# A change to a kernel

A Trainium2 kernel in raw Bass. Each change is traced through the code before it is run; then its result is given, and at the end why.

## The inputs

From the reference program:

~~~python
kernel_name = 'mk_prb_d1_jaxref_r4_6e888b'
~~~

The reference program's inputs, by name, type and shape:

~~~text
L0_attn_x: float32 [8, 1024, 256]
L0_attn_Wq: float32 [256, 256]
L0_attn_bq: float32 [256]
L0_attn_Wk: float32 [256, 256]
L0_attn_bk: float32 [256]
L0_attn_Wv: float32 [256, 256]
L0_attn_bv: float32 [256]
L0_attn_Wo: float32 [256, 256]
L0_attn_bo: float32 [256]
L0_ffn_Wg: float32 [256, 8]
L0_ffn_W1: float32 [8, 256, 352]
L0_ffn_W2: float32 [8, 256, 352]
L0_ffn_W3: float32 [8, 352, 256]
L0_ffn_Ws1: float32 [256, 704]
L0_ffn_Ws2: float32 [256, 704]
L0_ffn_Ws3: float32 [704, 256]
~~~

## The kernel

This version passes the check below. Parts that the changes do not touch are left out, as marked.

~~~python
from contextlib import ExitStack
import numpy as np
import concourse.bass as bass
from concourse import mybir
F32 = mybir.dt.float32
F32R = mybir.dt.float32r
I32 = mybir.dt.int32
ALU = mybir.AluOpType
ACT = mybir.ActivationFunctionType
AX = mybir.AxisListType
P = 128
NB, S, D = 8, 1024, 256
N = NB * S
NH, HD = 16, 16
NE, HE = 8, 352
HC = ((0, 128), (128, 128), (256, 96))
GT = 512
NG = N // GT
NT = N // P
BT = 256
NBLK = (2 * N - NE) // BT + NE
NSLOT = NBLK * BT
NCMP = N // BT
NPAIR = NB * NH // 2
NUP = 3 * NBLK
RAW = 4 * HE + 3 * D
W2_AT, W3_AT = 2 * HE, 4 * HE
PIECES = ((0, W2_AT), (W2_AT, W3_AT), (W3_AT, RAW))
SCALE = float(HD) ** -0.5
EPS = 1e-5
AHEAD = 64
FIRST = 5
# ... lines 33 to 42 stand in the diff
SCAT_AT = 26
SEMS = (
    "c_ident c_bor c_wq c_wk c_wv c_w c_ali c_one c_pad c_r x0 x1 x2 x3 xn0 xn1 xn2 qh0 qh1 ql0 ql1 vs0 vs1 op0 op1 op2 op3 md0 md1 mx0 mx1 "
    "vst asd sdw asb ox0 ox1 zero wd xg0 xg1 sc0 sc1 wb0 wb1 wb2 xs0 xs1 xs2 xs3 yr0 yr1 xr0 xr1 oro ga0 ga1 ga2 ga3 res "
    "xt qkmm vmm mxmm smm pv rtmm sct gmm up down sdn "
    "wsplh woh xh qkh vev exp acc1 rte wsh sch sg hh yev och "
    "wspll bq wol st ag ve norm xl qkl mxred m16 mtr rcp rt rtm rtd rtw rts rtp rtc wslv scl hf hl ocl s1 gf fin "
    "nhalf rstd lgc vad pad vcp ones zmem mng mnh mnl nrm wslp xb ya"
).split()
class Turn:
    def __init__(self, e, sem):
        self.e, self.sem, self.seen = e, sem, {}
    def wait_ge(self, name, value):
        if value > self.seen.get(name, 0):
            self.seen[name] = value
            self.e.wait_ge(self.sem[name], value)
class Order:
    def run(self):
# ... lines 61 to 63 left out
        for half in range(2):
            self.norm(0, half)
        self.split_weights()
        self.columns(0)
        self.stats(1, 0)
        self.stats(1, 1)
        self.split_wo()
        self.pad(0)
        self.stats(2, 0)
        for half in range(2):
            self.norm(1, half)
        self.stats(2, 1)
        n = 0
        rows0 = 0
        for g in range(NG):
            if g + 3 < NG:
                self.stats(g + 3, 0)
            if g + 2 < NG:
                self.norm(g + 2, 0)
            if 0 < g and g + 1 < NG:
                self.columns(g + 1)
# ... lines 85 to 91 stand in the diff
                    self.project_v(g, o - 4)
                if o == 4 and g == 0:
                    self.columns(1)
                if o == 1 and g + 2 < NG:
                    self.norm(g + 2, 1)
                if o == 3 and g + 3 < NG:
# ... lines 98 to 107 stand in the diff
            if rows0 == 1:
                self.place_rows(0)
            if rows0 or n >= 36:
                rows0 += 1
                if rows0 == 1:
                    self.max_rows(0)
            for r in range(4):
# ... lines 115 to 121 stand in the diff
                self.gather_weights(s // 8 - NPAIR + 5)
                self.load_slots(s // 8 - NPAIR + 5)
            if s == 8 * NPAIR - 8:
                self.load_slots(3)
            if s >= 8 * NPAIR - 8 and s % 8 in (2, 4, 6):
                self.split_block(0, s % 8 // 2 - 1)
        self.slot_columns(0)
        for s in range(8 * NPAIR, 8 * NPAIR + 2):
            n = self.attention(s, n)
        self.block_up(0, 0)
        self.split_block(1, 0)
        for b in range(NBLK):
            if b:
                self.block_up(b, 0)
            if b < NBLK - 1:
                self.slot_columns(b + 1)
            self.block_up(b, 1)
            if b == 0:
                self.heads(NPAIR - 1, 1)
# ... lines 141 to 149 left out
            if b < 2:
                self.heads(NPAIR - 1, b + 2)
# ... lines 152 to 162 left out
        for g in range(NG + 1):
            if 0 < g < NG:
# ... lines 165 to 167 left out
            if g < NG:
                self.shared_up(g, 0, 1)
                self.o_columns(g)
                self.shared_up(g, 0, 2)
            if 1 <= g < NG:
                self.load_res(g)
                for j in range(4):
                    self.gather_rows(g, j)
            if g < NG:
                if g + 1 < NG:
                    self.load_o(g + 1)
                self.shared_up(g, 1, 0)
                if g + 1 < NG:
                    self.group_columns(g + 1)
                self.shared_up(g, 1, 1)
                self.shared_up(g, 1, 2)
                if g + 2 < NG:
                    self.load_rows(g + 2)
        self.end()
# ... lines 187 to 195 stand in the diff
                elif c == "u":
                    if n < 32 * NPAIR:
# ... lines 198 to 213 stand in the diff
        if s % 2 and s // 2 < NBLK:
            self.clear_slots(s // 2, 32 * r + 4 * kc)
        g, half = divmod(r - SCAT_AT, 2)
        if 0 <= g < NG and kc % 2:
            self.scatter_rows(g, 4 * half + kc // 2, 32 * r + 4 * kc)
        if kc == 3 and half == 0 and 0 <= g + 1 < NG:
            self.load_group(g + 1)
        if r % 8 in (3, 5) and r < NPAIR - 8:
            if kc == 1:
                self.load_v(r // 8 + 1, r % 8 // 4)
            elif kc == 7:
                self.spread_v(r // 8 + 1, r % 8 // 4)
        if s % 4 == 3:
            self.route(s // 4)
        return n
    def next_pair(self, r):
        if r >= 1:
            self.heads(r - 1, 0)
# ... lines 232 to 238 stand in the diff
    def begin(self): pass
    def stats(self, g, half): pass
    def split_weights(self): pass
    def norm(self, g, half): pass
    def columns(self, g): pass
    def split_wo(self): pass
    def pad(self, i): pass
    def ones_rows(self): pass
    def project_qk(self, g, o): pass
    def project_v(self, g, j): pass
    def store_qk(self, g): pass
    def finish_v(self, g): pass
    def max_unit(self, n, bank=None): pass
    def max_rows(self, r): pass
    def place_rows(self, r): pass
    def load_v(self, b, f): pass
    def spread_v(self, b, f): pass
    def load_pair(self, r, i): pass
    def begin_heads(self): pass
    def scores(self, r, kc, hh, half): pass
    def values(self, r, kc, v): pass
# ... lines 260 to 274 left out
    def load_res(self, g): pass
    def shared_up(self, g, x, hc): pass
    def shared_down(self, g): pass
    def gather_rows(self, g, j): pass
    def o_columns(self, g): pass
    def end(self): pass
class Ring(Order):
    def __init__(self):
        self.turns = []
        self.run()
    def max_unit(self, n, bank=None):
        if bank is None:
            self.turns.append(("max", n))
    def route(self, i):
        if i == 15:
            self.turns += [("count", 0), ("count", 1)]
    def bank(self, what, i):
# ... lines 292 to 297 stand in the diff
    ctx = ExitStack()
    with ctx:
        sem = {n: ctx.enter_context(nc.semaphore("s_" + n)) for n in SEMS}
        def sbuf(stack, name, shape, dt=F32):
            return stack.enter_context(nc.sbuf_tensor(name, shape, dt))
        def dram(name, shape):
            return nc.dram_tensor(name, shape, F32).ap()
        ps = ctx.enter_context(nc.psum_tensor("ps", [P, 8, 512], F32))
        Xn = dram("Xn", [N, D])
        QKh = dram("QKh", [2 * D, N])
        QKl = dram("QKl", [2 * D, N])
        Vd = dram("Vd", [N, D])
        Alid = dram("Alid", [2, NH, 2, S])
        Oned = dram("Oned", [4, 4 * S])
        Wd = dram("Wd", [(NE + 2) * P, RAW])
        Xs = dram("Xs", [NSLOT, D])
        Ys = dram("Ys", [NSLOT, D])
        OTd = dram("OTd", [NPAIR, P, GT])
# ... lines 316 to 327 left out
        bor = sbuf(ctx, "bor", [P, D])
        Lg = sbuf(ctx, "Lg", [P, NT, NE])
        prob = sbuf(ctx, "prob", [P, 2, NT])
        slot = sbuf(ctx, "slot", [P, 2, NT], I32)
        widx = sbuf(ctx, "widx", [P, NBLK], I32)
        vst = sbuf(ctx, "vst", [P, 4, D])
        mx = sbuf(ctx, "mx", [P, 2, 2, 8, 2])
        m16 = sbuf(ctx, "m16", [P, 2, 2, 8])
        mneg = sbuf(ctx, "mneg", [P, 2, 2, 2, 8])
        mT = sbuf(ctx, "mT", [P, 2, 32])
        xr = sbuf(ctx, "xr", [P, 2, 4, D])
        OPS = sbuf(ctx, "OPS", [P, 12 * S], F32R)
        QO = OPS[:, 0:4 * S].rearrange("p (k n) -> p k n", k=4)
        KO = OPS[:, 4 * S:8 * S].rearrange("p (k n) -> p k n", k=4)
        VB = sbuf(ctx, "VB", [P, 8 * S])
        vb = VB[:, :].rearrange("p (b c n) -> p b c n", b=2, c=8)
        A = ExitStack()
# ... lines 345 to 353 stand in the diff
        mv = sbuf(A, "mv", [P, 2, 4, 2])
        veps = sbuf(A, "veps", [P, 2, 4])
        rstd = sbuf(A, "rstd", [P, 2, 4])
        xn = sbuf(A, "xn", [P, 3, 4, D])
# ... lines 358 to 363 stand in the diff
        pta = sbuf(B, "pta", [P, NPT // 2, S])
        WRb = [sbuf(B, f"WR{i}", [P, RAW]) for i in range(3)]
        WB0 = sbuf(B, "WB0", [P, 2 * RAW], F32R)
        accs = sbuf(B, "accs", [P, 2, GT])
        asum = sbuf(B, "asum", [P, GT])
        sq = sbuf(B, "sq", [P, HD])
        mone = sbuf(B, "mone", [P, HD])
        sbuf(B, "spare", [P, 2 * S - 3 * GT - 2 * HD])
        ptb = sbuf(B, "ptb", [P, NPT // 2, S])
        zero = sbuf(B, "zero", [P, D])
        rt = {n: sbuf(B, "r_" + n, [P, NT, NE]) for n in ("eq", "o1", "o2", "t", "pa", "pb")}
        rt["rk"] = rt["eq"]
        rs = {n: sbuf(B, "r_" + n, [P, NT]) for n in ("m1", "m2", "r", "s")}
        cnt = {n: sbuf(B, "r_" + n, [P, NE]) for n in ("nb", "ia", "ib", "base")}
        cmpn = rt["t"][:, :, :].rearrange("p n e -> p (n e)")[:, 0:NE * NCMP].rearrange("p (e j) -> p e j", e=NE)
        cmpb = sbuf(B, "cmpb", [P, NBLK, NE])
        bex = sbuf(B, "bex", [P, NBLK])
# ... lines 381 to 388 left out
        WB = [sbuf(C, "WB0c", [P, 2 * RAW], F32R)]
# ... lines 390 to 392 left out
        CH = OPS[:, 8192:10240].rearrange("p (b c n) -> p b c n", b=2, c=2)
        CL = OPS[:, 10240:12288].rearrange("p (b c n) -> p b c n", b=2, c=2)
# ... lines 395 to 403 left out
        ring = Ring()
# ... lines 405 to 409 left out
        def over_tiles(a):
            return a.rearrange("p (u e) -> p u e", u=1).broadcast_to([P, NT, NE])
        def over_experts(a):
            return a.rearrange("p (n u) -> p n u", u=1).broadcast_to([P, NT, NE])
        def projections_over(w):
            w.wait_ge("lgc", NG)
            w.wait_ge("vmm", 4 * NG)
            w.wait_ge("wol", 1)
            for k in range(2):
                w.wait_ge(f"qh{k}", 16 * NG // 2)
                w.wait_ge(f"ql{k}", 16 * NG // 2)
                w.wait_ge(f"vs{k}", 16 * NG // 2)
            for k in range(3):
                w.wait_ge(f"xn{k}", 16 * len(range(k, NG, 3)))
        def attention_over(w):
            for k in range(2):
                w.wait_ge(f"ox{k}", 16 * NPAIR // 2)
            w.wait_ge("acc1", NPAIR)
            w.wait_ge("vcp", 2 * NB)
        class Tensor(Order):
            def __init__(self, e):
                self.e, self.w = e, Turn(e, sem)
            def mm(self, o, l, r, start, stop):
                return self.e.matmul(o, l, r, start=start, stop=stop)
            def mm3(self, o, ks, start=True, stop=True):
                n = 3 * len(ks)
                i = 0
                for lh, ll, rh, rl in ks:
                    for l, r in ((ll, rh), (lh, rl), (lh, rh)):
                        last = self.mm(o, l, r, start and i == 0, stop and i == n - 1)
                        i += 1
                return last
            def turn(self, o, in_):
# ... lines 443 to 456 stand in the diff
                if i >= 3 and o < 4:
                    self.w.wait_ge("qkh", 4 * g + o + 1)
                    self.w.wait_ge("qkl", 4 * g + o + 1)
                elif i >= 3:
                    self.w.wait_ge("vev", 4 * g + o - 3)
                return 4 + i % 3
            def project_qk(self, g, o):
                k, c0 = g % 2, (o % 2) * P
                self.w.wait_ge("xh", g + 1)
                self.w.wait_ge("xl", g + 1)
                self.w.wait_ge("wspll", 3)
                bank = self.project_bank(8 * g + o)
                self.mm3(ps[:, bank, :], [(Wqk["h"][:, o // 2, c, c0:c0 + P], Wqk["l"][:, o // 2, c, c0:c0 + P],
# ... lines 470 to 476 stand in the diff
            def ring_bank(self, what, i):
                at = ring.turns.index((what, i))
                if at >= 4:
                    was, j = ring.turns[at - 4]
                    if was == "max":
                        self.w.wait_ge("mxred", j + 1)
# ... lines 483 to 501 stand in the diff
                k, h0, n = r % 4, 64 * hh, 32 * r + 4 * kc + 2 * hh + half
                self.w.wait_ge(f"op{k}", 256 * (r // 4 + 1))
                self.w.wait_ge(f"mx{r % 2}", 32 * (r // 2 + 1))
# ... lines 505 to 510 stand in the diff
            def values(self, r, kc, v):
                b, j = divmod(r, NH // 2)
                for c in range(kc, kc + 2):
                    at = slice(max(CUTS[v] - GT * (c - kc), 0), min(CUTS[v + 1] - GT * (c - kc), GT))
                    if at.start >= at.stop:
                        continue
                    n = 16 * r + 2 * c
                    self.w.wait_ge("exp", 2 * n + 4)
# ... lines 519 to 526 stand in the diff
                            done = self.mm(ps[32 * g4:32 * g4 + 32, 3, at],
                                           vb[:, b % 2, c, 32 * (2 * j + hh):32 * (2 * j + hh) + 32],
                                           pt(n + hh)[:, half * GT:(half + 1) * GT][:, at], c == 0 and v == 0,
                                           c == 7 and v == 2)
                    if at.stop == GT:
                        done.then_inc(sem["pv"], 1)
            def route(self, i):
                if i != 15:
                    return
                flat = rt["eq"][:, :, :].rearrange("p n e -> p (n e)")
                self.w.wait_ge("rtm", 1)
                self.w.wait_ge("c_r", 32)
                self.w.wait_ge("ones", 1)
                b0 = self.ring_bank("count", 0)
                self.mm(ps[:, b0, :], tri[:, :], flat, True, True)
                b1 = self.ring_bank("count", 1)
                self.mm(ps[:, b1, :], onesm[:, :], flat, True, True).then_inc(sem["rtmm"], 1)
            def slot_columns(self, b):
                k = b % 2
                self.w.wait_ge(f"xs{b % 4}", 16 * (b // 4 + 1))
                if b < 2:
                    self.w.wait_ge("exp", 32 * NPAIR)
                self.w.wait_ge("sch", b - 1)
                self.w.wait_ge("scl", b - 1)
                for c in range(2):
                    for j in range(2):
                        q = self.turn(ps[:, k, (2 * c + j) * P:(2 * c + j + 1) * P], xslot(b)[:, j, c * P:(c + 1) * P])
                q.then_inc(sem["sct"], 1)
            def operands(self, xh, xl, wt, at, hn):
                return [(wt[:, at + c * HE:at + c * HE + hn], wt[:, RAW + at + c * HE:RAW + at + c * HE + hn],
                         xh[:, c, :], xl[:, c, :]) for c in range(2)]
            def block_up(self, b, hc):
                h0, hn = HC[hc]
                n = 3 * b + hc
                bank, wt = 2 + n % 4, WB[b % 3]
                xh, xl = CH[:, b % 2, :, 0:BT], CL[:, b % 2, :, 0:BT]
# ... lines 563 to 566 left out
                if n < 4:
                    self.w.wait_ge("exp", 32 * NPAIR)
                    self.w.wait_ge("acc1", NPAIR)
                    self.w.wait_ge("mxred", 32 * NPAIR)
                self.w.wait_ge("hf", n - 3)
                self.mm3(ps[0:hn, bank, 0:BT], self.operands(xh, xl, wt, h0, hn))
                self.mm3(ps[0:hn, bank, BT:2 * BT], self.operands(xh, xl, wt, W2_AT + h0, hn)).then_inc(sem["up"], 1)
            def block_down(self, b):
                bank, wt = 6 + b % 2, WB[b % 3]
                self.w.wait_ge("wslv", 2 * b + 2)
                if b < 2:
                    self.w.wait_ge("mxred", 32 * NPAIR)
                self.w.wait_ge("yev", b - 1)
                for j in range(2):
                    ks = []
                    for hc in range(3):
                        n, hn, a = 3 * b + hc, HC[hc][1], W3_AT + hc * D
                        self.w.wait_ge("hh", n + 1)
# ... lines 585 to 587 left out
                    q = self.mm3(ps[:, bank, j * D:(j + 1) * D], ks)
                q.then_inc(sem["down"], 1)
            def group_columns(self, g):
# ... lines 591 to 596 left out
                for c in range(2):
                    for j in range(4):
                        q = self.turn(ps[:, c, j * P:(j + 1) * P], xr[:, b % 2, j, c * P:(c + 1) * P])
                q.then_inc(sem["sct"], 1)
            def shared_up(self, g, x, hc):
# ... lines 602 to 611 left out
                self.mm3(ps[0:hn, banks[0], :], self.operands(CH[:, k, :, :], CL[:, k, :, :], wt, h0, hn)
                         ).then_inc(sem["gmm"], 1)
                self.w.wait_ge("hf", n - 1)
                self.mm3(ps[0:hn, banks[1], :], self.operands(CH[:, k, :, :], CL[:, k, :, :], wt, W2_AT + h0, hn)
                         ).then_inc(sem["up"], 1)
            def shared_down(self, g):
# ... lines 618 to 622 left out
                for j in range(4):
                    col = slice(j * P, (j + 1) * P)
                    self.mm3(ps[:, 6 + j // 2, (j % 2) * D:(j % 2) * D + D],
                             [(OH[:, c, col], OL[:, c, col], WoH[:, c, :], WoL[:, c, :]) for c in range(2)],
                             j % 2 == 0, False)
                for j in range(4):
                    col = slice(j * P, (j + 1) * P)
                    ks = []
                    for x in range(2):
                        wt = WB[(NBLK + x) % 3]
                        for hc in range(3):
                            n, hn, a = up_index(g, x, hc), HC[hc][1], W3_AT + hc * D
                            self.w.wait_ge("hh", n + 1)
# ... lines 636 to 638 left out
                    self.mm3(ps[:, 6 + j // 2, (j % 2) * D:(j % 2) * D + D], ks, False, j % 2 == 1
                             ).then_inc(sem["sdn"], 1)
        class Scalar(Order):
            def __init__(self, e):
                self.e, self.w = e, Turn(e, sem)
            def begin(self):
                e = self.e
                e.dma_start(Wst[:, 0, :, :], rows(t["Wq"])).then_inc(sem["c_wq"], 16)
                e.dma_start(Wst[:, 1, :, :], rows(t["Wk"])).then_inc(sem["c_wk"], 16)
                e.dma_start(Wvst[:, :, 0:D], rows(t["Wv"])).then_inc(sem["c_wv"], 16)
                e.dma_start(Wvst[:, :, D:D + NE], rows(t["Wg"])).then_inc(sem["c_wv"], 16)
            def split_weights(self):
                e = self.e
                self.w.wait_ge("c_wq", 16)
                e.activation(Wqk["h"][:, 0, :, :], Wst[:, 0, :, :], ACT.Copy, scale=SCALE).then_inc(sem["wsplh"], 1)
                self.w.wait_ge("c_wk", 16)
                e.copy(Wqk["h"][:, 1, :, :], Wst[:, 1, :, :]).then_inc(sem["wsplh"], 1)
                self.w.wait_ge("c_wv", 32)
                e.copy(Wv["h"][:, :, :], Wvst[:, :, :]).then_inc(sem["wsplh"], 1)
            def split_wo(self):
# ... lines 659 to 668 stand in the diff
                self.w.wait_ge("wol", 1)
                self.w.wait_ge(f"qh{k}", 16 * (g // 2))
                self.w.wait_ge(f"ql{k}", 16 * (g // 2))
                self.w.wait_ge("qkmm", 4 * g + o + 1)
# ... lines 673 to 686 stand in the diff
            def values(self, r, kc, v):
                if kc == 6 and v == 2:
                    projections_over(self.w)
                    self.w.wait_ge(f"ox{r % 2}", 16 * (r // 2))
                    self.w.wait_ge("pv", 8 * (r + 1))
                    self.e.copy(accs[:, r % 2, :], ps[:, 3, :]).then_inc(sem["acc1"], 1)
            def route(self, i):
                if i == 11:
                    self.w.wait_ge("rtd", 1)
                    self.e.activation(rs["s"][:, :], rs["s"][:, :], ACT.Exp).then_inc(sem["rte"], 1)
            def split_block(self, b, i):
                if b > NBLK + 1:
                    return
                lo, hi = PIECES[i]
                self.w.wait_ge(f"wb{b % 3}", 16 * (b // 3 + 1))
                self.w.wait_ge("down", b - 2)
                if b in (1, 2):
                    self.w.wait_ge("acc1", NPAIR)
                    self.w.wait_ge("zero", 16 * NBLK)
                    self.w.wait_ge("wd", 80 * (NE + 2))
                self.e.copy(WB[b % 3][:, lo:hi], WR[b % 3][:, lo:hi]).then_inc(sem["wsh"], 1)
            def slot_columns(self, b):
# ... lines 709 to 711 left out
                self.e.copy(CH[:, k, :, 0:BT], ps[:, k, :].rearrange("p (c n) -> p c n", c=2)).then_inc(sem["sch"], 1)
            def block_up(self, b, hc):
                hn, n = HC[hc][1], 3 * b + hc
                s, k, bank = n % 8, n % 4, 2 + n % 4
                self.w.wait_ge("hf", n - 3)
                self.w.wait_ge("up", n + 1)
                self.e.activation(sgq[0:hn, k, :], ps[0:hn, bank, 0:BT], ACT.Silu).then_inc(sem["sg"], 1)
# ... lines 719 to 722 left out
                self.e.copy(HH[0:hn, s, 0:BT], hfq[0:hn, k, :]).then_inc(sem["hh"], 1)
            def block_down(self, b):
                k, bank = b % 2, 6 + b % 2
                self.w.wait_ge(f"yr{k}", 16 * (b // 2))
                self.w.wait_ge("down", b + 1)
                self.e.copy(yr[:, k, 0:2, :].rearrange("p j d -> p (j d)"), ps[:, bank, :]).then_inc(sem["yev"], 1)
            def group_columns(self, g):
# ... lines 730 to 732 left out
                self.e.copy(CH[:, b % 2, :, :], ps[:, 0:2, :]).then_inc(sem["sch"], 1)
            def o_columns(self, g):
                self.w.wait_ge("sdn", 4 * g)
                self.w.wait_ge("oro", 32 * (g + 1))
                self.e.copy(OH[:, :, :], orow[:, :, :]).then_inc(sem["och"], 1)
            def shared_up(self, g, x, hc):
# ... lines 739 to 742 left out
                self.e.activation(sg[0:hn, k, :], ps[0:hn, 2 + 2 * (n % 2), :], ACT.Silu).then_inc(sem["sg"], 1)
# ... lines 744 to 748 left out
                self.e.copy(HH[0:hn, s, :], hf[0:hn, k, :]).then_inc(sem["hh"], 1)
        class Vector(Order):
# ... lines 751 to 753 left out
            def stats(self, g, half):
                e, k = self.e, g % 2
                self.w.wait_ge(f"x{g % 4}", 16 * (g // 4 + 1))
                for j in (2 * half, 2 * half + 1):
                    q = e.bn_stats(stats[:, k, j, :], xt[:, g % 4, j, :])
                q.then_inc(sem["st"], 1)
                if half:
# ... lines 761 to 766 left out
            def split_weights(self):
# ... lines 768 to 773 left out
                                ALU.subtract).then_inc(sem["wspll"], 1)
                self.w.wait_ge("wsplh", 3)
                e.tensor_tensor(Wv["l"][:, :, :], Wvst[:, :, :], Wv["h"][:, :, :].bitcast(F32),
                                ALU.subtract).then_inc(sem["wspll"], 1)
            def split_wo(self):
                e = self.e
                self.w.wait_ge("c_w", 64)
                e.tensor_scalar(bqk[:, 0:2], bqk[:, 0:2], SCALE, None, ALU.mult).then_inc(sem["bq"], 1)
                self.w.wait_ge("woh", 1)
                e.tensor_tensor(WoL[:, :, :], Wost, WoH[:, :, :].bitcast(F32), ALU.subtract).then_inc(sem["wol"], 1)
            def norm(self, g, half):
                k, n = g % 2, g % 3
                self.w.wait_ge("rstd", g + 1)
                self.w.wait_ge("xt", g - 2)
                self.w.wait_ge(f"xn{n}", 16 * (g // 3))
                for j in (2 * half, 2 * half + 1):
                    q = self.e.tensor_scalar(xn[:, n, j, :], xt[:, g % 4, j, :], mv[:, k, j, 0:1],
# ... lines 791 to 800 stand in the diff
                self.w.wait_ge("bq", 1)
                self.w.wait_ge(f"ql{k}", 16 * (g // 2))
                self.w.wait_ge("qkh", 4 * g + o + 1)
                self.e.scalar_tensor_tensor(qkL[:, k, o, :], ps[:, bank, :], bqk[:, o:o + 1],
# ... lines 805 to 814 stand in the diff
                    self.w.wait_ge("mxmm", n + 1)
                    self.e.reduce_max(mx[:, r % 2, hh, i, :], ps[:, bank - 1:bank + 1, :], AX.X).then_inc(sem["mxred"], 2)
                if u == 31:
                    self.w.wait_ge("mxred", n + 1)
                    self.w.wait_ge("mnl", r - 1)
                    self.e.tensor_reduce(m16[:, r % 2, :, :], mx[:, r % 2, :, :, :], AX.X, ALU.max).then_inc(sem["m16"], 1)
            def max_rows(self, r):
                self.w.wait_ge("mnl", r + 1)
                self.w.wait_ge(f"md{r % 2}", 16 * (r // 2))
                self.e.transpose(mT[:, r % 2, :], mneg[:, r % 2, :, :, :].rearrange("p h l i -> p (h l i)")
                                 ).then_inc(sem["mtr"], 1)
            def route(self, i):
                next(self.routing, None)
            def chain(self, q):
                q.then_inc(sem["rt"], 1)
                self.done = self.w.seen.get("rt", 0) + 1
                self.w.wait_ge("rt", self.done)
# ... lines 832 to 842 left out
            def route_tokens(self):
                e, w, chain = self.e, self.w, self.chain
                projections_over(w)
# ... lines 846 to 864 left out
                b0 = ps[:, ring.bank("count", 0), :].rearrange("p (n e) -> p n e", e=NE)
                b1 = ps[:, ring.bank("count", 1), :].rearrange("p (n e) -> p n e", e=NE)
# ... lines 867 to 881 left out
                chain(e.tensor_tensor(cmpn[:, :, :], total.rearrange("p (e u) -> p e u", u=1).broadcast_to([P, NE, NCMP]),
                                      crow[:, 8:8 + NCMP].rearrange("p (u j) -> p u j", u=1).broadcast_to([P, NE, NCMP]),
# ... lines 884 to 891 left out
                while sh < NE:
                    chain(e.tensor_copy(ib[:, 0:sh], ia[:, 0:sh]))
                    yield
                    chain(e.tensor_tensor(ib[:, sh:NE], ia[:, sh:NE], ia[:, 0:NE - sh], ALU.add))
# ... lines 896 to 900 left out
                chain(e.tensor_tensor(
                    cmpb[:, :, :],
                    crow[:, 8 + NCMP:8 + NCMP + NBLK].rearrange("p (b u) -> p b u", u=1).broadcast_to([P, NBLK, NE]),
                    ia[:, :].rearrange("p (u e) -> p u e", u=1).broadcast_to([P, NBLK, NE]), ALU.is_ge))
# ... lines 905 to 907 left out
                chain(e.tensor_scalar(bex[:, :], bex[:, :], float(NE - 1), float(P), ALU.min, ALU.mult))
# ... lines 909 to 933 left out
            def slot_columns(self, b):
# ... lines 935 to 937 left out
                self.e.tensor_tensor(CL[:, k, :, 0:BT], ps[:, k, :].rearrange("p (c n) -> p c n", c=2),
                                     CH[:, k, :, 0:BT].bitcast(F32), ALU.subtract).then_inc(sem["scl"], 1)
            def block_up(self, b, hc):
                e = self.e
                hn, n = HC[hc][1], 3 * b + hc
                s, k, bank = n % 8, n % 4, 2 + n % 4
                self.w.wait_ge("hh", n - 3)
                self.w.wait_ge("hl", n - 3)
                self.w.wait_ge("sg", n + 1)
                e.tensor_tensor(hfq[0:hn, k, :], ps[0:hn, bank, BT:2 * BT], sgq[0:hn, k, :], ALU.mult
# ... lines 948 to 950 left out
                self.w.wait_ge("hh", n + 1)
                e.tensor_tensor(HL[0:hn, s, 0:BT], hfq[0:hn, k, :], HH[0:hn, s, 0:BT].bitcast(F32),
                                ALU.subtract).then_inc(sem["hl"], 1)
            def group_columns(self, g):
# ... lines 955 to 957 left out
                self.e.tensor_tensor(CL[:, b % 2, :, :], ps[:, 0:2, :], CH[:, b % 2, :, :].bitcast(F32),
# ... lines 959 to 964 left out
            def shared_up(self, g, x, hc):
# ... lines 966 to 968 left out
                self.w.wait_ge("hh", max(n - 1, NUP))
# ... lines 970 to 972 left out
                e.tensor_tensor(hf[0:hn, k, :], ps[0:hn, 3 + 2 * (n % 2), :], sg[0:hn, k, :], ALU.mult
                                ).then_inc(sem["hf"], 1)
                self.w.wait_ge("hh", n + 1)
                e.tensor_tensor(HL[0:hn, s, :], hf[0:hn, k, :], HH[0:hn, s, :].bitcast(F32),
                                ALU.subtract).then_inc(sem["hl"], 1)
            def shared_down(self, g):
# ... lines 979 to 981 left out
                for j in range(4):
# ... lines 983 to 985 left out
                    e.scalar_tensor_tensor(yr[:, k, j, :], gath[:, j, 0, :], prob[:, 0, i:i + 1],
                                           ps[:, 6 + j // 2, (j % 2) * D:(j % 2) * D + D], ALU.mult, ALU.add
# ... lines 988 to 991 left out
                if g == NG - 1:
# ... lines 993 to 1001 left out
        class Pool(Order):
# ... lines 1003 to 1015 left out
            def stats(self, g, half):
                if half:
# ... lines 1018 to 1021 left out
            def pad(self, i):
                if i >= NPAD:
                    return
                self.w.wait_ge("rstd", min(i + 2, NG))
                self.e.memset(vb.rearrange("p b c (h d) -> p (b c) h d", d=32)[:, 2 * i:2 * i + 2, :, HD:32], 1.0
                              ).then_inc(sem["pad"], 1)
            def finish_v(self, g):
                e, k = self.e, g % 2
                self.w.wait_ge("vad", g)
                self.w.wait_ge("vev", 4 * g + 4)
                e.tensor_copy(Lg[:, 4 * g:4 * g + 4, :], vs[:, k, :, D:D + NE]).then_inc(sem["lgc"], 1)
                self.w.wait_ge("c_w", 64)
                e.tensor_tensor(vs[:, k, :, 0:D], vs[:, k, :, 0:D],
                                bvr[:, :].rearrange("p (u d) -> p u d", u=1).broadcast_to([P, 4, D]), ALU.add
                                ).then_inc(sem["vad"], 1)
# ... lines 1037 to 1048 left out
            def begin_heads(self):
                e = self.e
                projections_over(self.w)
                e.dma_start(tri[:, :], t["c_tri"]).then_inc(sem["c_r"], 16)
                e.dma_start(crow[:, :], t["c_row"]).then_inc(sem["c_r"], 16)
                e.memset(onesm[:, :], 1.0).then_inc(sem["ones"], 1)
                e.memset(mone[:, :], -1.0).then_inc(sem["ones"], 1)
                e.memset(zero[:, :], 0.0).then_inc(sem["zmem"], 1)
            def max_unit(self, n, bank=None):
                e = self.e
                r, u = divmod(n, 32)
                k2 = r % 2
                if u == 31:
                    self.w.wait_ge("m16", r + 1)
                    e.tensor_scalar(m16[:, k2, :, :], m16[:, k2, :, :], -1.0, None, ALU.mult).then_inc(sem["mng"], 1)
                    self.w.wait_ge("mtr", r - 1)
                    self.w.wait_ge("mng", r + 1)
                    e.tensor_copy(mneg[:, k2, :, 0, :].bitcast(F32R), m16[:, k2, :, :]).then_inc(sem["mnh"], 1)
                    self.w.wait_ge("mnh", r + 1)
                    e.tensor_tensor(mneg[:, k2, :, 1, :], m16[:, k2, :, :], mneg[:, k2, :, 0, :], ALU.subtract
                                    ).then_inc(sem["mnl"], 1)
# ... lines 1070 to 1079 left out
            def pack_expert(self, x):
                e = self.e
                if x < NE:
                    w1, w2, w3 = t["W1"][x], t["W2"][x], t["W3"][x]
                else:
                    a = (x - NE) * HE
# ... lines 1086 to 1105 left out
            def scatter_rows(self, g, i, n):
# ... lines 1107 to 1111 left out
                j, c = divmod(i, 2)
# ... lines 1113 to 1115 left out
            def gather_weights(self, b):
                k = b % 3
                if b < NBLK:
                    self.w.wait_ge("rtw", 1)
                    self.w.wait_ge("wd", 80 * (NE + 2))
# ... lines 1121 to 1125 left out
                else:
                    e0 = (NE + b - NBLK) * P
# ... lines 1128 to 1153 left out
            def shared_down(self, g):
# ... lines 1155 to 1160 left out
                if g < NG - 1:
# ... lines 1162 to 1164 left out
        class Sync(Order):
# ... lines 1166 to 1170 left out
            def begin(self):
# ... lines 1172 to 1180 left out
                e.dma_start(bvr[:, :], t["bv"].rearrange("(a n) -> a n", a=1).broadcast_to([P, D])
# ... lines 1182 to 1186 left out
            def norm(self, g, half):
                if half:
                    self.w.wait_ge("norm", 2 * g + 2)
                    self.e.dma_start(xn_v[g], xn[:, g % 3, :, :]).then_inc(sem[f"xn{g % 3}"], 16)
                    if g + 4 < NG:
                        self.load_x(g + 4)
            def store_qk(self, g):
                k = g % 2
                at = slice(g * GT, (g + 1) * GT)
                self.w.wait_ge("qkh", 4 * g + 4)
                self.e.dma_start(QKh.rearrange("(o p) n -> p o n", p=P)[:, :, at], qkH[:, k, :, :].bitcast(F32)
                                 ).then_inc(sem[f"qh{k}"], 16)
                self.w.wait_ge("qkl", 4 * g + 4)
                self.e.dma_start(QKl.rearrange("(o p) n -> p o n", p=P)[:, :, at], qkL[:, k, :, :].bitcast(F32)
                                 ).then_inc(sem[f"ql{k}"], 16)
            def finish_v(self, g):
                k = g % 2
                self.w.wait_ge("vad", g + 1)
                self.e.dma_start(v_v[g], vs[:, k, :, 0:D]).then_inc(sem[f"vs{k}"], 16)
            def load_pair(self, r, i):
                b, j = divmod(r, NH // 2)
                k = r % 4
                at = slice(b * S, (b + 1) * S)
# ... lines 1210 to 1214 left out
                for f in range(2):
                    self.w.wait_ge(f"qh{f}", 16 * (b + 1))
                    self.w.wait_ge(f"ql{f}", 16 * (b + 1))
# ... lines 1218 to 1232 left out
            def place_rows(self, r):
                self.w.wait_ge(f"md{r % 2}", 16 * (r // 2 + 1))
                for hh in range(2):
                    self.e.dma_start(QO[64 * hh + 52:64 * hh + 54, r % 4, :].bitcast(F32),
                                     Md[r % 2, 16 * P * hh:16 * P * (hh + 1)].rearrange("(l n) -> l n", l=2)
                                     ).then_inc(sem[f"mx{r % 2}"], 16)
            def heads(self, r, i):
# ... lines 1240 to 1245 left out
                elif i == 1:
# ... lines 1247 to 1249 left out
                elif i == 2:
# ... lines 1251 to 1257 left out
            def load_slots(self, b):
                self.w.wait_ge("zero", 16 * NBLK)
                for k in range(2):
                    self.w.wait_ge(f"sc{k}", 64 * NG)
# ... lines 1262 to 1277 left out
            def load_res(self, g):
                self.w.wait_ge("acc1", NPAIR)
                self.w.wait_ge("ya", g)
                self.e.dma_start(xres, x_v[g]).then_inc(sem["res"], 16)
            def shared_down(self, g):
                k = g % 2
                if g < NG - 1:
# ... lines 1285 to 1290 left out
            def end(self):
                self.w.wait_ge("yr0", 16 * ((NBLK + 1) // 2 + NG // 2))
                self.w.wait_ge("yr1", 16 * (NBLK // 2 + NG // 2 + 3))
# ... lines 1294 to 1309 left out
def constants():
    slopes = (1.0 / 2.0 ** (np.arange(NH, dtype=np.float32) / NH)).astype(np.float32)
    k = np.arange(S, dtype=np.float32) - (S - 1)
# ... lines 1313 to 1319 left out
    return {"c_ident": np.eye(P, dtype=np.float32), "c_one": np.ones((4, 4 * S), np.float32), "c_alibi": alibi, "c_tri": tri, "c_row": row}
_NAMES = {"L0_attn_x": "x", "L0_attn_Wq": "Wq", "L0_attn_bq": "bq", "L0_attn_Wk": "Wk", "L0_attn_bk": "bk",
          "L0_attn_Wv": "Wv", "L0_attn_bv": "bv", "L0_attn_Wo": "Wo", "L0_attn_bo": "bo", "L0_ffn_Wg": "Wg",
          "L0_ffn_W1": "W1", "L0_ffn_W2": "W2", "L0_ffn_W3": "W3", "L0_ffn_Ws1": "Ws1", "L0_ffn_Ws2": "Ws2",
          "L0_ffn_Ws3": "Ws3"}
def kernel(**inputs):
# ... lines 1326 to 1334 left out
    out = nc.dram_tensor("out_0", (NB, S, D), F32, kind="ExternalOutput").ap()
# ... lines 1336 to 1338 left out
~~~

## The check

Each version is built for the chip and then run in the instruction-level simulator with its race detector on. The run must end, and the outputs must be finite and agree with the reference within bounds. A version can fail by a data race, a semaphore race, a deadlock, NaN or inf, wrong values, a read of memory that it has not written, or a refusal by the build. The simulator fills memory that was never written with NaN and refuses most reads of bytes that still belong to an earlier tile. The race detector takes semaphore waits and drains, with what follows from them, as order. Queue order serves between TensorE's matmuls and transposes, except in the row-tile case below; on another engine it does not order a compute instruction's write after an earlier compute instruction's read, whatever the distance. It also counts as data races, when nothing orders them, two engines on one PSUM bank and 32-partition quadrant, reads included; two matmuls from different row tiles of one tiling mode into one bank and quadrant; and two Pool instructions in which different Q7 cores both read or both write the same 16 partitions, the cores being counted from each operand's start partition. A wait on an engine's compute instruction covers its earlier compute instructions. Most reads of SBUF or PSUM bytes last written under another tensor's name are refused, padding included.

## Change 1, to the kernel above

~~~diff
--- before.py
+++ after.py
@@ -33,10 +33,12 @@
 PAIR_AT = (2, 6, 11, 13)
 V_AT = 10
 NPAD = 8
-UNITS = (0, 2, 5, 7)
+UNITS = (1, 5)
+MAX_BANKS = (2, 3, 7)
 CUTS = (0, 352, 672, 2 * 512)
 ORDER = "SuSuSuPSuSuSuPSuSuP"
-ORDER0 = "SuuSuuSuuPSuSuuSuPSuuSuP"
+RAMP = ("SuSuuSuPSuSuSuPSuuSuP", "SuSuuSuPSuSuSuPSuSuP", "SuSuuSuPSuSuSuPSuSuP", "SuSuuSuPSuSuSuPSuSuP")
+FIRST_STEP = "LSuuSuLSuSuLSuSuLSuSuuP"
 DOUBLE = (2, 6, 10, 14)
 KMAX, KEXP = 52, 54
 NPT = 8
@@ -85,7 +87,7 @@
             self.pad(g + 1)
             if g == 0:
                 self.ones_rows()
-            for o in range(8):
+            for o in range(8 if g < NG - 1 else 4):
                 if o < 4:
                     self.project_qk(g, o)
                 else:
@@ -98,10 +100,12 @@
                     self.stats(g + 3, 1)
                 if o == 3:
                     self.store_qk(g)
-                if g >= FIRST and o in UNITS and n < AHEAD:
-                    self.max_unit(n, 7)
-                    n += 1
-            self.finish_v(g)
+                if g >= FIRST and (o in UNITS or g == NG - 1 and o == 3):
+                    for i in range(2):
+                        self.max_unit(n, MAX_BANKS[n % 3])
+                        n += 1
+            if g < NG - 1:
+                self.finish_v(g)
             if 0 <= g - V_AT < 2:
                 self.load_v(0, g - V_AT)
                 self.spread_v(0, g - V_AT)
@@ -115,7 +119,6 @@
                 if 0 <= g - PAIR_AT[r] < 2:
                     for i in range(2):
                         self.load_pair(r, 2 * (g - PAIR_AT[r]) + i)
-        self.begin_heads()
         for s in range(8 * NPAIR):
             n = self.attention(s, n)
             if s % 8 == 0 and NPAIR - 5 <= s // 8 < NPAIR - 2:
@@ -187,9 +190,12 @@
     def attention(self, s, n):
         r, kc = divmod(s, 8)
         if s % 2 == 0:
-            i = v = 0
-            for c in ORDER if r else ORDER0:
-                if c == "S":
+            i = v = last = 0
+            for c in FIRST_STEP if s == 0 else RAMP[kc // 2] if r < 4 else ORDER:
+                if c == "L":
+                    self.project_v(NG - 1, last)
+                    last += 1
+                elif c == "S":
                     if r < NPAIR:
                         self.scores(r, kc + i // 4, i // 2 % 2, i % 2)
                     i += 1
@@ -198,16 +204,19 @@
                         self.max_unit(n)
                         n += 1
                 else:
-                    if v == 1 and kc == (0 if r else 4) and r + 1 < NPAIR:
+                    if v == (1 if r else 2) and kc == (4 if r < 4 else 0) and r + 1 < NPAIR:
                         self.max_rows(r + 1)
                     if s >= 2:
                         self.values(*divmod(s - 2, 8), v)
                     v += 1
+            if s == 0:
+                self.finish_v(NG - 1)
+                self.begin_heads()
             if kc == 0:
                 self.next_pair(r)
-            elif kc == 6 and r == 0:
-                self.place_rows(1)
-            elif kc >= 4 and r >= 1:
+            elif kc == 6 and r < 4:
+                self.place_rows(r + 1)
+            if kc >= 4 and r >= 1:
                 self.heads(r - 1, kc // 2 - 1)
         if r % 2 == 0 and r // 2 < NE + 2 and kc == 1:
             self.pack_expert(r // 2)
@@ -232,7 +241,7 @@
         for i in range(4):
             if 1 <= r and r + 3 < NPAIR:
                 self.load_pair(r + 3, i)
-            if i == 1 and 1 <= r and r + 1 < NPAIR:
+            if i == 1 and 4 <= r and r + 1 < NPAIR:
                 self.place_rows(r + 1)
         if r >= 2:
             self.heads(r - 2, 3)
@@ -292,6 +301,11 @@
         return 4 + self.turns.index((what, i)) % 4
 def rows(w):
     return w.rearrange("(c p) n -> p c n", p=P)
+def unit(n):
+    r, u = divmod(n, 32)
+    if r < 2:
+        return r, 1 - u % 2, u // 4, u // 2 % 2
+    return r, 1 - u // 2 % 2, u // 4, u % 2
 def up_index(g, x, hc):
     return NUP + 6 * g + 3 * x + hc
 def build(nc, t, out):
@@ -345,9 +359,7 @@
         Wst = sbuf(A, "Wst", [P, 2, 2, D])
         Wqk = {k: sbuf(A, "W" + k, [P, 2, 2, D], F32R) for k in ("h", "l")}
         Wvst = sbuf(A, "Wvst", [P, 2, D + NE])
-        Wv = {k: sbuf(A, "Wv" + k, [P, 2, D + NE], F32R) for k in ("h", "l")}
         bqk = sbuf(A, "bqk", [P, 4])
-        bvr = sbuf(A, "bvr", [P, D])
         nhalf = sbuf(A, "nhalf", [P, 4])
         xt = sbuf(A, "xt", [P, 4, 4, D])
         stats = sbuf(A, "stats", [P, 2, 4, 6])
@@ -358,6 +370,8 @@
         XH, XL = (sbuf(A, n, [P, 2, 2, GT], F32R) for n in ("XH", "XL"))
         qkH, qkL = (sbuf(A, n, [P, 2, 4, GT], F32R) for n in ("qkH", "qkL"))
         vs = sbuf(A, "vs", [P, 2, 4, D + NE])
+        Wv = {k: sbuf(A, "Wv" + k, [P, 2, D + NE], F32R) for k in ("h", "l")}
+        bvr = sbuf(A, "bvr", [P, D])
         Wost = vs[:, 1, 0:2, 0:D]
         A.close()
         B = ExitStack()
@@ -443,14 +457,13 @@
                 return self.e.transpose(o, in_, ident[:, :])
             def columns(self, g):
                 w = self.w
-                b = 2 * (g % 2)
                 w.wait_ge("c_ident", 16)
                 w.wait_ge("norm", 2 * g + 2)
-                w.wait_ge("xh", g - 1)
-                w.wait_ge("xl", g - 1)
+                w.wait_ge("xh", g)
+                w.wait_ge("xl", g)
                 for c in range(2):
                     for j in range(4):
-                        last = self.turn(ps[:, b + c, j * P:(j + 1) * P], xn[:, g % 3, j, c * P:(c + 1) * P])
+                        last = self.turn(ps[:, c, j * P:(j + 1) * P], xn[:, g % 3, j, c * P:(c + 1) * P])
                 last.then_inc(sem["xt"], 1)
             def project_bank(self, i):
                 g, o = divmod(i - 3, 8)
@@ -470,7 +483,12 @@
                                            XH[:, k, c, :], XL[:, k, c, :]) for c in range(2)]).then_inc(sem["qkmm"], 1)
             def project_v(self, g, j):
                 k = g % 2
-                bank = self.project_bank(8 * g + 4 + j)
+                if g < NG - 1:
+                    bank = self.project_bank(8 * g + 4 + j)
+                else:
+                    bank = 3
+                    self.w.wait_ge("mxred", ring.turns[0][1])
+                    self.w.wait_ge("vev", 4 * g + j)
                 self.mm3(ps[:, bank, 0:D + NE], [(XH[:, k, c, j * P:(j + 1) * P], XL[:, k, c, j * P:(j + 1) * P],
                                                   Wv["h"][:, c, :], Wv["l"][:, c, :])
                                                  for c in range(2)]).then_inc(sem["vmm"], 1)
@@ -483,19 +501,20 @@
                     else:
                         self.w.wait_ge("rtc", j + 1)
                 else:
-                    self.w.wait_ge("vev", 4 * NG)
+                    self.w.wait_ge("qkh", 4 * NG)
+                    self.w.wait_ge("qkl", 4 * NG)
+                    self.w.wait_ge("vev", 4 * (NG - 1))
                     if at == 3:
                         self.w.wait_ge("mxred", ring.turns[0][1])
                 return 4 + at % 4
             def max_unit(self, n, bank=None):
-                r, u = divmod(n, 32)
-                hh, i, half = 1 - u // 2 % 2, u // 4, u % 2
+                r, hh, i, half = unit(n)
                 k, h0 = r % 4, 64 * hh
                 self.w.wait_ge(f"op{k}", 256 * (r // 4 + 1))
                 if bank is None:
                     bank = self.ring_bank("max", n)
                 else:
-                    self.w.wait_ge("mxred", n)
+                    self.w.wait_ge("mxred", n - 2)
                 self.mm(ps[:, bank, :], QO[h0:h0 + KMAX, k, i * P:(i + 1) * P],
                         KO[h0:h0 + KMAX, k, half * GT:(half + 1) * GT], True, True).then_inc(sem["mxmm"], 1)
             def scores(self, r, kc, hh, half):
@@ -505,6 +524,7 @@
                 if n < 3:
                     self.w.wait_ge("xh", NG)
                     self.w.wait_ge("xl", NG)
+                    self.w.wait_ge("mxred", ring.turns[0][1])
                 self.w.wait_ge("exp", n - 2)
                 self.mm(ps[:, n % 3, :], KO[h0:h0 + KEXP, k, kc * P:(kc + 1) * P],
                         QO[h0:h0 + KEXP, k, half * GT:(half + 1) * GT], True, True).then_inc(sem["smm"], 1)
@@ -519,8 +539,7 @@
                     self.w.wait_ge("vcp", 2 * b + 2)
                     if c == 0:
                         self.w.wait_ge("acc1", r)
-                        self.w.wait_ge("xh", NG)
-                        self.w.wait_ge("xl", NG)
+                        self.w.wait_ge("vev", 4 * NG)
                     for hh in range(2):
                         for half in range(2):
                             g4 = 2 * hh + half
@@ -659,10 +678,9 @@
                 self.w.wait_ge("c_w", 64)
                 self.e.copy(WoH[:, :, :], Wost).then_inc(sem["woh"], 1)
             def columns(self, g):
-                b = 2 * (g % 2)
                 self.w.wait_ge("vmm", 4 * (g - 1))
                 self.w.wait_ge("xt", g + 1)
-                self.e.copy(XH[:, g % 2, :, :], ps[:, b:b + 2, :]).then_inc(sem["xh"], 1)
+                self.e.copy(XH[:, g % 2, :, :], ps[:, 0:2, :]).then_inc(sem["xh"], 1)
             def project_qk(self, g, o):
                 k, bank = g % 2, 4 + (8 * g + o) % 3
                 self.w.wait_ge("bq", 1)
@@ -673,14 +691,16 @@
                 self.e.activation(qkH[:, k, o, :], ps[:, bank, :], ACT.Identity,
                                   bias=bqk[:, o:o + 1]).then_inc(sem["qkh"], 1)
             def project_v(self, g, j):
-                k, bank = g % 2, 4 + (8 * g + 4 + j) % 3
+                k, bank = g % 2, 4 + (8 * g + 4 + j) % 3 if g < NG - 1 else 3
                 self.w.wait_ge(f"vs{k}", 16 * (g // 2))
                 self.w.wait_ge("vmm", 4 * g + j + 1)
                 self.e.copy(vs[:, k, j, :], ps[:, bank, 0:D + NE]).then_inc(sem["vev"], 1)
             def scores(self, r, kc, hh, half):
                 m, n = 16 * r + 2 * kc + hh, 32 * r + 4 * kc + 2 * hh + half
                 if m % NPT >= NPT // 2:
-                    projections_over(self.w)
+                    for k in range(2):
+                        self.w.wait_ge(f"qh{k}", 16 * NG // 2)
+                        self.w.wait_ge(f"ql{k}", 16 * NG // 2)
                 self.w.wait_ge("pv", m // 2 - 3)
                 self.w.wait_ge("smm", n + 1)
                 self.e.activation(pt(m)[:, half * GT:(half + 1) * GT], ps[:, n % 3, :], ACT.Exp).then_inc(sem["exp"], 1)
@@ -791,10 +811,10 @@
                                              rstd[:, k, j:j + 1], ALU.subtract, ALU.mult)
                 q.then_inc(sem["norm"], 1)
             def columns(self, g):
-                k, b = g % 2, 2 * (g % 2)
+                k = g % 2
                 self.w.wait_ge("vmm", 4 * (g - 1))
                 self.w.wait_ge("xh", g + 1)
-                self.e.tensor_tensor(XL[:, k, :, :], ps[:, b:b + 2, :], XH[:, k, :, :].bitcast(F32),
+                self.e.tensor_tensor(XL[:, k, :, :], ps[:, 0:2, :], XH[:, k, :, :].bitcast(F32),
                                      ALU.subtract).then_inc(sem["xl"], 1)
             def project_qk(self, g, o):
                 k, bank = g % 2, 4 + (8 * g + o) % 3
@@ -805,10 +825,10 @@
                                             qkH[:, k, o, :].bitcast(F32), ALU.add, ALU.subtract
                                             ).then_inc(sem["qkl"], 1)
             def max_unit(self, n, bank=None):
-                r, u = divmod(n, 32)
-                hh, i, half = 1 - u // 2 % 2, u // 4, u % 2
+                u = n % 32
+                r, hh, i, half = unit(n)
                 bank = ring.bank("max", n) if bank is None else bank
-                if u // 2 not in DOUBLE or r < 3:
+                if u // 2 not in DOUBLE or n < 192:
                     self.w.wait_ge("mxmm", n + 1)
                     self.e.reduce_max(mx[:, r % 2, hh, i, half:half + 1], ps[:, bank, :], AX.X).then_inc(sem["mxred"], 1)
                 elif half:
~~~

### Trace

1. Hunks in order.
- Constants: `UNITS` changes, `MAX_BANKS = (2, 3, 7)`, `RAMP`, `FIRST_STEP` are new; `ORDER0` goes.
- `run`: group 15 does only o = 0..3, max units come in twos, `finish_v(15)` and `begin_heads` move into attention step 0.
- `attention`: "L" calls `project_v(15, j)`; `max_rows` and `place_rows` are retimed for r < 4; `elif kc >= 4` becomes `if`. `next_pair` places rows only from r = 4.
- `unit(n)` gives a new index order for pairs 0 and 1.
- SBUF: `Wv` and `bvr` move to the end of stack A.
- Tensor: `columns` uses banks 0 and 1 only; `project_v(15)` uses bank 3; ring, max, scores and values waits change.
- Scalar: matching banks; exp into the upper tiles waits only for qh and ql.
- Vector: matching banks; doubles start at n = 192.

2. Unit counts. Groups 5..14 give 4 each (o = 1 and 5), so 40. Group 15 gives 2 at o = 1 and 2 at o = 3, so n = 44 on entry, and `ring.turns[0][1]` is 44. `FIRST_STEP` has 8 S, 10 u, 4 L and 1 P. `RAMP[0]` has 10 u, the others 9, each with 8 S and 3 P. One pair in the ramp is 10+9+9+9 = 37, and 44 + 4·37 = 192. That equals the new double threshold, and from r = 4 on it is 32 per pair. The guard `n < 32 * NPAIR` stops at 2048.

3. Columns, now without a second bank pair. The tensor stream waits `xh >= g` and `xl >= g`, so both readers of group g-1 have left banks 0 and 1. At g = 1 these are values 1. The copy for columns(g) needs `vmm >= 4*(g-1)`; columns(2) is issued in group 1, after group 0's four V matmuls. No cycle arises.

4. Early max banks. Unit n takes bank `MAX_BANKS[n % 3]` and waits `mxred >= n - 2`, meaning unit n-3 is reduced, which is the previous user of that bank. Units 0 and 1 sit in row tiles 64 and 0 but in banks 2 and 3. Columns no longer touch 2 and 3, and projections use 4 to 6. Vector reaches each unit after the `project_qk` of the same o, whose matmuls are issued earlier, so the wait is live.

5. Does `project_v(15, j)` in bank 3 meet anything? It waits `mxred >= 44`, so all early units are reduced, and `vev >= 60 + j`, the preceding evacuation. Scalar parses `4 + ... if g < NG - 1 else 3` as bank 3. Scalar and Tensor follow the same string, L0 S S L1, so the vev wait cannot cross the exp waits. `vs1 >= 112` needs stores of groups 1..13, all issued. Values into bank 3 wait `vev >= 64`.

6. Score and ring banks. Scores n < 3 wait xh, xl = 16 and mxred = 44, covering banks 0, 1 and 2. Ring turns 0..2 (banks 4, 5, 6) wait qkh, qkl = 64 and vev = 60; group 15's Q/K were their last users. Turn 3 (bank 7) adds mxred 44. From turn 4 on, the wait is for the unit four turns back. Doubles begin at even n, with n - 44 keeping n modulo 4, so u = 4, 5 gets banks 4, 5. The two count turns move this by two, to 6, 7, still adjacent.

7. SBUF in words. A: Wst 0..1024, Wqk to 3072, Wvst to 3600, bqk and nhalf, padding included, to 3616, xt to 7712, small ones to 7792, xn to 10864, XH/XL to 14960, qkH/qkL to 23152, vs to 25264, Wv to 26320, bvr to 26576. B: pta 0..4096, WR to 10624, WB0 to 14976, accs, asum, sq, mone and spare to 17024, ptb to 21120. So ptb lies wholly over qkH/qkL, and pta over Wst, Wqk, Wvst, bqk, nhalf and the start of xt slot 0. The line defining `pt` is left out; the half-dependent wait suggests pta is the lower half.

8. Is exp into pta ordered after reads of bqk? Project_bank for V of group 15 used to wait for qkl, and that call is gone. Scalar read bqk in qkh 64, Vector in qkl 64. The first score waits mxred 44. The last reduction stands after qkl 64 on Vector, and that one waited for qkh 64; completion of a later instruction covers earlier ones. Exp waits smm, so both reads are covered. Wqk's last reads precede the score on Tensor. The xt slot 0 readers (group 12) precede that reduction too.

9. Exp into ptb waits qh0, qh1, ql0, ql1 = 128. The stores are the last readers of qkH and qkL, since the ql store follows qkl, which read qkH. XH, XL, Wv, vs and bvr are still live in step 0, but ptb does not reach them. Accs still waits on `projections_over`.

10. Other B writers during step 0: `begin_heads` now follows `finish_v(15)` and keeps `projections_over`, whose vs1 = 128 needs vad 16, the reader of bvr. Vector routing starts at s = 3 with the same waits, which include vmm 64 for Wv. `pack_expert(0)` at s = 1 is after it on Pool. Its body is partly left out.

11. Max rows. Pair 1 ends at n = 63, the first u of kc = 4 (54 + 9 = 63); `max_rows(1)` stands at the third P there, n = 72. Pair 2 ends at 95; `max_rows(2)` is in r = 1 kc = 4, from n = 100. Pair 3 ends at 127, against 137 for r = 2; pair 4 at 159, against 174; pair 5 at 191, `max_rows(5)` in r = 4. None waits for a unit not yet issued.

12. Reuse of mx. Pair 2 starts at n = 64, and Vector waited mnl 1 in `max_rows(0)` at group 13 (n = 36). Pair 3 starts at 96 after `max_rows(1)`, pair 4 at 128 after `max_rows(2)`, 5 at 160 after 3, 6 at 192 after 4. Pool's `mtr >= r - 1` is met likewise: pair 3 at 127 needs 2. Both mneg and m16 are thus ordered.

13. Placements: row 0 in group 14, rows 1..4 at kc = 6 of r = 0..3, 5 onward in `next_pair`. Each pair once. The `if` keeps heads at kc = 6 for r ≥ 1. Operand loads: pair 4's max starts at 128 in r = 2, loaded in r = 1; pair 5 at 160 in r = 3, loaded in r = 2; pair 6 at 192, loaded in r = 3. The waits in `load_pair` are partly left out; their counts go by pair, and `unit` permutes only inside pairs.

14. `unit` for r < 2: u gives hh = 1 - u%2, i = u//4, half = u//2%2, all 32 triples once. Tensor and Vector share the function, so each value lands in its own mx cell.

15. Weighing. No fault was found in the printed lines. The riskiest new access is the early exp into pta over bqk, closed by `self.w.wait_ge("mxred", ring.turns[0][1])`, which Tensor meets first in `project_v(15, 0)`; next is ptb, closed by the qh and ql waits. Doubt remains for left-out lines. A pass is expected.

Verdict before the run: it passes the check (chance of passing: 83 in 100).

### Result

The version passed the check. It also gave the right result on a Trainium2 chip.

## Why change 1 passed

A near version failed with a data race:

~~~text
RaceCondition: Single-core race (core 0)
WRITE(pta) without proper synchronization with prior op READ(bvr) which is Pool instruction #75, but this WRITE is only synchronized with Pool instructions through #73.
Prior Instruction I-36374 :  PL TensorTensor out=[dt.float32@vs_set+1056:[[2112, 128], [264, 4], [1, 256]]] in=[dt.float32@vs_set+1056:[[2112, 128], [264, 4], [1, 256]], dt.float32@bvr_set:[[256, 128], [0, 4], [1, 256]]] op=AluOpType.add  update:S[s_vad]++1
Current Instruction I-29594 : ACT Activation wait:S[s_smm]>=8 out=[dt.float32@pta_set+3584:[[4096, 128], [1, 512]]] in=[dt.float32@ps_set+512:[[4096, 128], [1, 512]], 0, 1, 0] func=ActivationFunctionType.Exp  update:S[s_exp]++1
~~~

From that version to this one:

~~~diff
--- before.py
+++ after.py
@@ -361,5 +361,4 @@
         Wvst = sbuf(A, "Wvst", [P, 2, D + NE])
         bqk = sbuf(A, "bqk", [P, 4])
-        bvr = sbuf(A, "bvr", [P, D])
         nhalf = sbuf(A, "nhalf", [P, 4])
         xt = sbuf(A, "xt", [P, 4, 4, D])
@@ -373,4 +372,5 @@
         vs = sbuf(A, "vs", [P, 2, 4, D + NE])
         Wv = {k: sbuf(A, "Wv" + k, [P, 2, D + NE], F32R) for k in ("h", "l")}
+        bvr = sbuf(A, "bvr", [P, D])
         Wost = vs[:, 1, 0:2, 0:D]
         A.close()
~~~

The easiest break is `bvr`. Group 15's V work now runs inside step 0, and `finish_v(NG - 1)` comes after that step's scores, so Pool adds `bvr` while Scalar is already writing exps. In `Scalar.scores` the lower tiles wait only for `pv` and `smm`; the `qh`/`ql` waits serve upper tiles, and nothing waits for `vad`.

What keeps it right is the line `bvr = sbuf(A, "bvr", [P, D])` placed after `Wv`. There `bvr` takes words 26320 to 26576 of stack A, while `pta` ends at 4096 and `ptb` at 21120.

The near version had it between `bqk` and `nhalf`, at words 3608 to 3864. The message's write `pta_set+3584`, 512 long, covers 3584 to 4096 and so all of `bvr`. Its `s_smm>=8` makes it score n = 7, in bank 1. The read is Pool's add on `vs_set+1056`, the k = 1 half, so likely group 15. Pool was covered only through #73, the read is #75.

In the kernel before the change, `Wv` stood ahead of `bqk`, which put `bvr` at 4664, past `pta`. The deciding rule comes from the message: a write needs synchronization with an earlier read on another engine.

The trace in hindsight. Steps 7 and 9 decided it: the recounted layout puts `bvr` at 26320 to 26576, clear of both exp buffers. Step 15 ranked the exp over `bqk` as riskiest and did not single out the placement of `bvr`, which the near version shows to be the tight spot. Step 4 is false in "Vector reaches each unit after the `project_qk` of the same o": the units come at o = 1 and 5 (and 3 in group 15), and o = 5 is `project_v`, which adds no printed Vector work. The wait there is still live. The counts 44, 37, 192 and the turns in steps 2, 6, 11 and 12 recount correctly. Steps 7, 10 and 13 leaned on left-out lines (`pt`, `pack_expert`, `load_pair`); the pass settles those for the simulator.

To carry over. When late projection work is moved under the first exps of attention, compute the word range of every buffer that work still reads, down to a small bias row, and compare it with each early-written buffer of the next stack; where they overlap, a wait must cover the reader.
